# A change to a kernel

A Trainium2 kernel in raw Bass. Each change is traced through the code before it is run; then its result is given, and at the end why.

## The inputs

From the reference program:

~~~python
kernel_name = 'mk_vit_tower_d2_tok_img512_r4_68f498'
~~~

The reference program's inputs, by name, type and shape:

~~~text
x: float32 [64, 3, 64, 64]
L0_tok_W: float32 [128, 768]
L0_tok_b: float32 [128]
L0_attn_W_in: float32 [512, 128]
L0_attn_b_in: float32 [512]
L0_attn_W_out: float32 [128, 256]
L0_attn_b_out: float32 [128]
L0_ffn_Wg: float32 [128, 8]
L0_ffn_W1: float32 [8, 128, 128]
L0_ffn_b1: float32 [8, 128]
L0_ffn_W2: float32 [8, 128, 128]
L0_ffn_b2: float32 [8, 128]
L0_ffn_gamma: float32 [8, 128]
L0_ffn_beta: float32 [8, 128]
L1_attn_Wq: float32 [8, 128, 128]
L1_attn_bq: float32 [8, 128]
L1_attn_Wk: float32 [8, 128, 128]
L1_attn_bk: float32 [8, 128]
L1_attn_Wv: float32 [8, 128, 128]
L1_attn_bv: float32 [8, 128]
L1_attn_Wo: float32 [1024, 128]
L1_ffn_gate_w: float32 [8, 128]
L1_ffn_biases: float32 [8]
L1_ffn_w1: float32 [8, 128, 256]
L1_ffn_w3: float32 [8, 128, 256]
L1_ffn_w2: float32 [8, 256, 128]
L1_ffn_sw1: float32 [128, 256]
L1_ffn_sw3: float32 [128, 256]
L1_ffn_sw2: float32 [256, 128]
~~~

## The kernel

This version passes the check below. Parts that the changes do not touch are left out, as marked.

~~~python
import math
import concourse.bass as bass
from concourse import mybir
from contextlib import ExitStack
ALU = mybir.AluOpType
ACT = mybir.ActivationFunctionType
AX = mybir.AxisListType
F32 = mybir.dt.float32
F32R = mybir.dt.float32r
BF16 = mybir.dt.bfloat16
U32 = mybir.dt.uint32
I32 = mybir.dt.int32
P = 128
D = 128
TOK = 1024
NT = TOK // P
HALVES = 2
HT = NT // HALVES
HC = HT * P
SEQ = 16
KC = 6
HG = 2
E0 = 8
E1 = 9
NH = 8
# ... lines 26 to 31 left out
def build(nc, t, out):
    with ExitStack() as ctx:
        def sb(name, shape, dt=F32):
            return ctx.enter_context(nc.sbuf_tensor(name, shape, dt))
        def sem(name):
            return ctx.enter_context(nc.semaphore(name))
        bank = [ctx.enter_context(nc.psum_tensor(f"bank{i}", [P, 512], F32)) for i in range(8)]
        x_in = sb("x_in", [P, NT, KC, P])
        x_place = x_in[:, :, :, :].rearrange("p i c k -> p (i c k)")
# ... lines 41 to 45 left out
        att_b = smalls[:, 4:4 + 3 * NH].rearrange("p (a n) -> p a n", n=NH)
# ... lines 47 to 54 stand in the diff
        m0_gamma = sb("m0_gamma", [P, E0, D])
# ... lines 56 to 59 left out
        ones = sb("ones", [P, P])
# ... lines 61 to 72 left out
        gru_bn = sb("gru_bn", [P, HG])
        gru_bh = sb("gru_bh", [P, HG])
        GH = sb("GH", [P, NH, D], F32R)
        GL = sb("GL", [P, NH, D], F32R)
        U = sb("U", [P, NH, D])
        bqk = sb("bqk", [P, NH])
        att_small = sb("att_small", [P, 3 * NH])
        att_ob = sb("att_ob", [P, D])
        w1H = sb("w1H", [P, E0, P], F32R)
        w1L = sb("w1L", [P, E0, P], F32R)
        w2_mean = sb("w2_mean", [P, E0])
        w2c = sb("w2c", [P, E0, D])
# ... lines 85 to 91 left out
        w13 += [w[:, :].rearrange("p (a c) n -> p a c n", a=2) for w in (w1H, w1L, GH, GL)]
# ... lines 93 to 95 left out
        hb = sb("hb", [P, NT, D])
        stats = sb("stats", [P, NT, 6])
        mv = sb("mv", [P, NT, 2])
        ve = sb("ve", [P, NT])
        rstd = sb("rstd", [P, NT])
        nmean = sb("nmean", [P, NT])
        shift = sb("shift", [P, NT])
        xn = sb("xn", [P, HALVES, HT, D])
# ... lines 104 to 106 left out
        gru = sb("gru", [P, 4 * HG, HC])
        gf = gru[:, 0:HG]
# ... lines 109 to 115 stand in the diff
        score_q = sb("score_q", [P, 2, 2 * NH, BLK])
# ... lines 117 to 127 left out
        comb1 = sb("comb1", [P, E1, NT])
# ... lines 129 to 135 stand in the diff
        coef = sb("coef", [P, 2, HT])
# ... lines 137 to 142 left out
        smalls_ld = sem("smalls_ld")
# ... lines 144 to 146 left out
        att_vo_ld = sem("att_vo_ld")
# ... lines 148 to 153 left out
        gru_hb = sem("gru_hb")
# ... lines 155 to 158 left out
        act_step = sem("act_step")
        tok_mm = sem("tok_mm")
        tok_ev = sem("tok_ev")
# ... lines 162 to 164 left out
        xn_rdy = sem("xn_rdy")
# ... lines 166 to 169 left out
        gru_split = sem("gru_split")
# ... lines 171 to 176 stand in the diff
        der_mm = sem("der_mm")
        der_hi = sem("der_hi")
        der_lo = sem("der_lo")
        small_mm = sem("small_mm")
        small_ev = sem("small_ev")
        bqk_rdy = sem("bqk_rdy")
        b2_parts = sem("b2_parts")
        b2x_rdy = sem("b2x_rdy")
        w2c_rdy = sem("w2c_rdy")
# ... lines 186 to 199 left out
        cf_rdy = sem("cf_rdy")
# ... lines 201 to 207 stand in the diff
        q_mm = sem("q_mm")
# ... lines 209 to 218 left out
        av_mm = sem("av_mm")
        av_hb = sem("av_hb")
        av_ev = sem("av_ev")
# ... lines 222 to 233 left out
        def half(a, hf):
            return a[:, hf * HT:(hf + 1) * HT]
        def cols(hf):
# ... lines 237 to 246 stand in the diff
            if u == U1 - 1 and i >= 2:
# ... lines 248 to 250 left out
        def _(sp):
            sp.dma_start(tok_w[:], t["tok_w"]).then_inc(tok_ld, 16)
            for i in range(NT):
                if i >= AHEAD:
                    sp.wait_ge(x_ld[i - AHEAD], 16)
# ... lines 256 to 258 left out
            sp.wait_ge(x_ld[NT - AHEAD], 16)
            sp.dma_start(m0_w1[:], t["m0_w1"]).then_inc(w1_ld, 16)
            sp.wait_ge(x_ld[NT - 2], 16)
            for dst, name in ((wqT, "wqT"), (wkT, "wkT")):
                sp.dma_start(dst, t[name]).then_inc(att_qk_ld, 16)
            sp.dma_start(gru_wo[:], t["gru_wo"]).then_inc(gru_o_ld, 16)
            sp.dma_start(m0_w2[:], t["m0_w2"]).then_inc(w2_ld, 16)
            for dst, name in ((wvT, "wvT"), (wo, "wo")):
                sp.dma_start(dst, t[name]).then_inc(att_vo_ld, 16)
            sp.dma_start(m0_gamma[:], t["m0_gamma"].unsqueeze(0).broadcast_to([P, E0, D])).then_inc(gamma_ld, 16)
# ... lines 269 to 281 left out
        def _(g):
            steps = [0]
            def step(ins):
                steps[0] += 1
                ins.then_inc(pool_step, 1)
                g.wait_ge(pool_step, steps[0])
# ... lines 288 to 301 left out
            first, second = slice(0, SEQ), slice(SEQ, BLK)
# ... lines 303 to 307 left out
            def root(n, hf):
                g.wait_ge(ln_var, n + 1)
                g.tensor_tensor(half(rstd, hf), half(ve, hf), expo[:], ALU.pow).then_inc(ln_rstd, 1)
                if n in ON_ACT:
                    g.wait_ge(ln_rstd, n + 1)
                    g.tensor_tensor(half(shift, hf), half(nmean, hf), half(rstd, hf), ALU.mult).then_inc(ln_shift, 1)
            g.wait_ge(smalls_ld, 16)
            g.tensor_tensor(bqk[:], att_b[:, 0], att_b[:, 1], ALU.mult).then_inc(bqk_rdy, 1)
            g.wait_ge(gru_w_ld, 16)
            step(g.tensor_tensor(gruH[:], gru_w[:], zero[:].broadcast_to([P, 4 * P]), ALU.add))
            g.tensor_tensor(gruL[:], gru_w[:], gruH[:].bitcast(F32), ALU.subtract).then_inc(gru_split, 1)
            def split_w1(e):
                g.wait_ge(w1_ld, 16)
# ... lines 321 to 329 stand in the diff
                g.tensor_tensor(half(gw2, hf)[:, :, 2 - count:2],
                                base_e[:, 0:HT * count].rearrange("p (i k) -> p i k", k=count), tiles,
# ... lines 332 to 356 stand in the diff
                g.wait_ge(u_rdy, u + 1)
# ... lines 358 to 380 stand in the diff
                g.wait_ge(m1_ld, 16 * 2)
                if e in (4, 5):
                    g.wait_ge(h_mm, U0)
                if e in (6, 7):
                    g.wait_ge(q_mm, HALVES * NH)
                g.tensor_tensor(high, m1_w13[:, e], zero[:].unsqueeze(2).broadcast_to([P, 4, P]),
                                ALU.add).then_inc(w13_high, 1)
                g.wait_ge(w13_high, e + 1)
                g.tensor_tensor(low, m1_w13[:, e], high.bitcast(F32), ALU.subtract).then_inc(w13_rdy, 1)
            def att_bias(hf):
                g.wait_ge(small_ev, 2)
                g.tensor_tensor(half(hb, hf), half(h, hf), att_ob[:].unsqueeze(1).broadcast_to([P, HT, D]),
                                ALU.add).then_inc(av_hb, 1)
            g.wait_ge(xn_rdy, 6)
# ... lines 395 to 398 left out
            root(6, 0)
# ... lines 400 to 403 left out
        def _(act):
            act.dma_start(rows[:], t["rows"].unsqueeze(0).broadcast_to([P, 2 * D + E0])).then_inc(rows_ld, 16)
            act.dma_start(smalls[:], t["smalls"]).then_inc(smalls_ld, 16)
# ... lines 407 to 410 left out
            def high_part(n, hf):
                act.wait_ge(xt_mm, n + 1)
                act.activation(xH[:, cols(hf)], bank[7][:], ACT.Copy).then_inc(xh_rdy, 1)
            def normalise(n, hf):
                act.wait_ge(ln_shift, ON_ACT.index(n) + 1)
                if n >= 2:
                    act.wait_ge(xt_mm, n - 1)
                for i in range(HT):
                    ti = hf * HT + i
                    ins = act.activation(xn[:, hf, i], h[:, ti], ACT.Identity, bias=shift[:, ti:ti + 1],
                                         scale=rstd[:, ti:ti + 1])
                ins.then_inc(xn_rdy, 1)
            def whole(n, hf):
                act.wait_ge(xl_rdy, n + 1)
                act.activation(xT[:, cols(hf)], bank[7][:], ACT.Copy).then_inc(xt_rdy, 1)
            def gru_sigmoids(hf, c):
                act.wait_ge(gru_mm, HG * hf + c + 1)
                if hf:
                    act.wait_ge(gru_scan, c + 1)
# ... lines 430 to 469 stand in the diff
                if u >= 2:
                    act.wait_ge(y_mm, u - 1)
                act.activation(hid0[:, u % 2], bank[4 + u % 2][:], ACT.Relu,
                               bias=m0_b1[:, u % E0:u % E0 + 1]).then_inc(hid_rdy, 1)
            def square(u):
                act.wait_ge(y_mm, u + 1)
                if u:
                    act.wait_ge(ss_rdy, u)
                for i in range(HT):
                    ins = act.activation(sqy[:, i], y0(u)[:, i * D:(i + 1) * D], ACT.Square,
                                         accum_out=ss[:, u % 4, i:i + 1])
                ins.then_inc(ss_rdy, 1)
            def deviation(u):
                act.wait_ge(ss_rdy, u + 1)
                if u >= 4:
# ... lines 485 to 519 stand in the diff
                act.wait_ge(q_mm, NH * hf + i + 1)
                if i == 0 and hf:
                    act.wait_ge(s_mm, 2)
                act.activation(qT[:, i], bank[Q_BANKS[(NH * hf + i) % 3]][:], ACT.Identity,
                               bias=att_small[:, i:i + 1]).then_inc(q_ev, 1)
# ... lines 525 to 527 left out
            def z_out(hf, tp):
                for j in range(4):
                    n = 4 * (2 * hf + tp) + j
                    act.wait_ge(z_mm, n + 1)
# ... lines 532 to 538 stand in the diff
            high_part(5, 1)
# ... lines 540 to 568 left out
        def _(pe):
# ... lines 570 to 573 left out
            def transposes(n, hf):
                pe.wait_ge(xn_rdy, n + 1)
# ... lines 576 to 586 left out
            def tokens(i):
                pe.wait_ge(x_ld[i], 16)
                if i >= 2:
                    pe.wait_ge(tok_ev, i - 1)
# ... lines 591 to 594 left out
            def gru_in(hf):
                x_ready(hf)
                for c in range(HG):
                    if hf:
                        pe.wait_ge(gru_sig, c + 1)
                        pe.wait_ge(gru_cand, c + 1)
# ... lines 601 to 604 left out
            def gru_project(hf):
                pe.wait_ge(gru_scan, HG * (hf + 1))
                pe.wait_ge(gru_o_ld, 16)
                for i in range(HT):
                    dst = bank[7 if hf else 4][:]
                    for c in range(HG):
                        ins = pe.matmul(dst[:, i * D:(i + 1) * D], gh[hf][:, c, i * P:(i + 1) * P], gru_wo[:, c],
# ... lines 612 to 623 stand in the diff
                tokens(i)
            transposes(0, 0)
            tokens(NT - 2)
            pe.wait_ge(gru_split, 1)
# ... lines 628 to 651 stand in the diff
                    ins = pe.matmul(bank[6 if n == 2 else 7][:, i * E0:(i + 1) * E0], xT[:, i * P:(i + 1) * P], weights,
# ... lines 653 to 659 left out
                three(bank[4 + u % 2][:], w1H[:, e], w1L[:, e], xH[:, cols(hf)], xL[:, cols(hf)]).then_inc(h_mm, 1)
# ... lines 661 to 673 stand in the diff
                    ins = pe.matmul(y0(u)[:, i * D:(i + 1) * D], hid0[:, u % 2, i * P:(i + 1) * P], w2c[:, e],
                                    start=False, stop=i == HT - 1, skip_group_check=True)
                ins.then_inc(y_mm, 1)
# ... lines 677 to 683 stand in the diff
                    ins = pe.matmul(bank[6][0:E0, i * P:(i + 1) * P], comb0[:, :, hf * HT + i], ident[:],
                                    start=True, stop=True)
                ins.then_inc(gT_mm, 1)
            def betas(hf):
                pe.wait_ge(gT_ev, hf + 1)
                pe.wait_ge(beta_ld, 16)
                for i in range(HT):
                    ins = pe.matmul(bank[6][:, i * D:(i + 1) * D], gT[:, hf, i * P:(i + 1) * P], m0_beta[:],
                                    start=True, stop=True)
                ins.then_inc(beta_mm, 1)
# ... lines 694 to 705 stand in the diff
            for u in range(U0):
                w2_product(u)
                if u + 2 < U0:
# ... lines 709 to 711 left out
                if u == 1:
                    pe.wait_ge(xt_rdy, 1)
# ... lines 714 to 729 stand in the diff
                for i in heads:
# ... lines 731 to 733 left out
                    three(bank[Q_BANKS[n % 3]][:], GH[:, i], GL[:, i],
                          xH[:, cols(hf)], xL[:, cols(hf)]).then_inc(q_mm, 1)
            def r_project(hf):
                pe.wait_ge(xt_rdy, HALVES + hf + 1)
# ... lines 738 to 744 stand in the diff
                                    start=True, stop=True)
                ins.then_inc(r_mm, 1)
            def scores(hf, tp):
                pe.wait_ge(q_ev, NH * (hf + 1))
                if hf:
                    pe.wait_ge(s_ev, tp + 1)
                else:
                    pe.wait_ge(u_rdy, U0)
                for i in range(2):
                    for j in range(4):
                        c = (2 * tp + i) * P + BLK * j
                        tok = hf * HC + c
                        ins = pe.matmul(v3(bank[2 + tp][BLK * j:BLK * (j + 1), i * 256:(i + 1) * 256], BLK),
                                        xT[:, tok:tok + BLK], qT[:, :, c:c + BLK], start=True, stop=False,
                                        skip_group_check=True)
                    for j in range(4):
                        ins = pe.matmul(v3(bank[2 + tp][BLK * j:BLK * (j + 1), i * 256:(i + 1) * 256], BLK),
                                        own_img[:], other_img[:].unsqueeze(1).broadcast_to([P, NH, BLK]),
                                        start=False, stop=True, skip_group_check=True)
                ins.then_inc(s_mm, 1)
            def attend(hf, tp):
# ... lines 766 to 772 left out
                for i in range(2):
                    for j in range(4):
                        rows = slice(BLK * j, BLK * (j + 1))
                        ins = pe.matmul(bank[Z_BANKS[j]][:, i * NH * BLK:(i + 1) * NH * BLK], xn[rows, hf, 2 * tp + i],
# ... lines 777 to 780 left out
            def project(hf, i):
# ... lines 782 to 785 left out
                for n in range(NH):
                    ins = pe.matmul(dst[:, i * D:(i + 1) * D], zT[hf][:, n, i * P:(i + 1) * P], U[:, n],
# ... lines 788 to 800 stand in the diff
            attend(0, 0)
            scores(1, 0)
            scores(1, 1)
# ... lines 804 to 815 left out
            def w13_products(u):
                e, hf = u % E1, u // E1
                pe.wait_ge(w13_rdy, e + 1)
                high, low = w13[e]
                for c in range(2):
# ... lines 821 to 823 left out
                    three(bank[r][:], high[:, c], low[:, c], xH[:, cols(hf)], xL[:, cols(hf)]).then_inc(a_mm, 1)
# ... lines 825 to 843 left out
            pe.wait_ge(av_ev, 2 * HALVES)
# ... lines 845 to 858 left out
        def _(v):
            steps = [0]
            def step(ins):
# ... lines 862 to 910 stand in the diff
            v.wait_ge(consts, 1)
# ... lines 912 to 915 left out
            def tokens_out(i):
                v.wait_ge(tok_mm, i + 1)
# ... lines 918 to 928 stand in the diff
                step(v.tensor_scalar(b2_mean[:], b2_mean[:], 1.0 / D, None, ALU.mult))
                step(v.tensor_scalar(b2c[:], m0_b2[:], b2_mean[:], None, ALU.subtract))
                step(v.tensor_copy(b2H[:], b2c[:]))
                v.tensor_copy(b2p[0:LOW, :], b2H[0:LOW, :].bitcast(F32))
                v.tensor_tensor(b2p[LOW:2 * LOW, :], b2c[LOW:2 * LOW, :], b2H[LOW:2 * LOW, :].bitcast(F32),
                                ALU.subtract).then_inc(b2_parts, 1)
            def candidate(hf, c):
                v.wait_ge(gru_sig, HG * hf + c + 1)
                v.scalar_tensor_tensor(gs[:, c], bank[c][:], gru_bh[:, c:c + 1], gs[:, c],
                                       ALU.add, ALU.max).then_inc(gru_cand, 1)
# ... lines 939 to 965 stand in the diff
                idf, second_w = scratch(b, 136, 2), scratch(b, 144, E0)
                one, cb = half(eq, hf), half(first_w, hf)
                step(v.tensor_copy(idf, half(idx, hf)[:, :, 0:2]))
                step(v.tensor_tensor(one, half(iota8, hf), idf[:, :, 0:1].broadcast_to([P, HT, E0]), ALU.is_equal))
                step(v.tensor_tensor(cb, one, w[:, :, 0:1].broadcast_to([P, HT, E0]), ALU.mult))
                step(v.tensor_tensor(one, half(iota8, hf), idf[:, :, 1:2].broadcast_to([P, HT, E0]), ALU.is_equal))
                step(v.tensor_tensor(second_w, one, w[:, :, 1:2].broadcast_to([P, HT, E0]), ALU.mult))
                return v.tensor_tensor(out_comb, cb.rearrange("p i e -> p e i"),
                                       second_w.rearrange("p i e -> p e i"), ALU.add)
            def two_best(hf):
                v.wait_ge(gate_mm, hf + 1)
                lg = v3(bank[6 + hf][:, hf * HT * E0:(hf + 1) * HT * E0], E0)
# ... lines 978 to 980 left out
                v.tensor_tensor(half(gwt, hf)[:, :, 0:1], half(top, hf)[:, :, 1:2], half(top, hf)[:, :, 0:1],
                                ALU.subtract).then_inc(gate_dif, 1)
# ... lines 983 to 986 left out
            def gates(hf):
                v.wait_ge(gate_exp, hf + 1)
                w = scratch(3, 128, 2)
                step(v.tensor_scalar(w[:, :, 0], half(gw2, hf)[:, :, 1], 1.0, None, ALU.add))
                step(v.reciprocal(w[:, :, 0], w[:, :, 0]))
# ... lines 992 to 1003 stand in the diff
                v.reciprocal(inv[:, k], sd[:, u % 4]).then_inc(inv_rdy, 1)
                v.wait_ge(inv_rdy, u + 1)
                v.tensor_tensor(coef[:, k], inv[:, k], comb0[:, e, hf * HT:(hf + 1) * HT], ALU.mult).then_inc(cf_rdy, 1)
                v.wait_ge(cf_rdy, u + 1)
                if u >= 2:
                    v.wait_ge(added, u - 1)
# ... lines 1010 to 1052 stand in the diff
                                ALU.add).then_inc(r_ev, 1)
                v.wait_ge(r_ev, hf + 1)
            def less_maximum(hf, tp, meanwhile=None):
# ... lines 1056 to 1060 left out
                if meanwhile:
                    meanwhile()
# ... lines 1063 to 1065 left out
                step(v.tensor_tensor(row[:, 0], row[:, 0], r, ALU.add))
                step(v.tensor_tensor(row[:, 1], row[:, 0], r, ALU.subtract))
                v.tensor_tensor(score_q[:, tp], score_q[:, tp], row[:, 1].unsqueeze(2).broadcast_to([P, 2 * NH, BLK]),
                                ALU.subtract).then_inc(s_sub, 1)
            def probabilities(hf, tp):
                m = 2 * hf + tp
                v.wait_ge(s_exp, m + 1)
                step(v.tensor_reduce(row[:, 2], score_q[:, tp], AX.X, ALU.add))
                step(v.reciprocal(row[:, 3], row[:, 2]))
                step(v.tensor_tensor(score_q[:, tp], score_q[:, tp],
                                     row[:, 3].unsqueeze(2).broadcast_to([P, 2 * NH, BLK]), ALU.mult))
                if hf:
# ... lines 1078 to 1084 stand in the diff
            query_constants(1)
            probabilities(0, 1)
            less_maximum(1, 0)
# ... lines 1088 to 1097 stand in the diff
                    v.wait_ge(silu_rdy, q + 1)
# ... lines 1099 to 1101 left out
                    v.tensor_tensor(hid1[:, u % 2, c], sa[:, r], bank[3 + r][:], ALU.mult).then_inc(hid1_rdy, 1)
            def accumulate(u):
# ... lines 1104 to 1106 left out
                for i in range(HT):
# ... lines 1108 to 1111 left out
                    ti = hf * HT + i
                    ins = v.scalar_tensor_tensor(h[:, ti], y1(u, i)[:, i * D:(i + 1) * D], comb1[:, e, ti:ti + 1],
                                                 h[:, ti], ALU.mult, ALU.add)
# ... lines 1115 to 1117 left out
            def biased_best(hf):
# ... lines 1119 to 1126 left out
                v.tensor_scalar(half(gwt, hf), half(top, hf)[:, :, 0:2], -1.0, None, ALU.mult).then_inc(gate_dif, 1)
# ... lines 1128 to 1159 left out
def kernel(**inputs):
    import numpy as np
    import concourse.bacc as bacc
    from concourse.bass_utils import run_bass_kernel_spmd
    a = {k: np.asarray(v) for k, v in inputs.items()}
    B = a["x"].shape[0]
    x = a["x"].reshape(B, 3, 4, 16, 4, 16).transpose(1, 3, 5, 0, 2, 4).reshape(KC, P, NT, P).transpose(2, 1, 0, 3)
    host = {
        "x": x,
        "tok_w": a["L0_tok_W"].T.reshape(KC, P, D).transpose(1, 0, 2),
        "rows": np.concatenate([a["L0_tok_b"], a["L0_attn_b_out"], a["L1_ffn_biases"]]),
        "smalls": np.concatenate([a["L0_attn_b_in"].reshape(4, P).T, a["L1_attn_bq"].T, a["L1_attn_bk"].T,
                                  a["L1_attn_bv"].T, a["L0_ffn_Wg"], a["L0_ffn_b1"].T, a["L1_ffn_gate_w"].T], axis=1),
# ... lines 1173 to 1179 stand in the diff
        "m0_w2": a["L0_ffn_W2"].transpose(1, 0, 2),
# ... lines 1181 to 1183 left out
        "m1_w13": np.concatenate([np.concatenate([a["L1_ffn_sw1"][None], a["L1_ffn_w1"]]),
                                  np.concatenate([a["L1_ffn_sw3"][None], a["L1_ffn_w3"]])],
                                 axis=2).transpose(1, 0, 2).reshape(D, E1, 4, P),
        "m1_w2": np.concatenate([a["L1_ffn_sw2"][None], a["L1_ffn_w2"]]).reshape(E1, 2, P, D).transpose(2, 0, 1, 3),
# ... lines 1188 to 1190 left out
    for name, value in host.items():
        arrays[f"in_{name}"] = np.ascontiguousarray(value)
# ... lines 1193 to 1196 left out
    return r.results[0]["out"].reshape(B, SEQ, D)
~~~

## The check

Each version is built for the chip and then run in the instruction-level simulator with its race detector on. The run must end, and the outputs must be finite and agree with the reference within bounds. A version can fail by a data race, a semaphore race, a deadlock, NaN or inf, wrong values, a read of memory that it has not written, or a refusal by the build. The simulator fills memory that was never written with NaN and refuses most reads of bytes that still belong to an earlier tile.

## Change 1, to the kernel above

~~~diff
--- before.py
+++ after.py
@@ -47,8 +47,10 @@
         m0_gate, m0_b1, m1_gate = (smalls[:, 4 + 3 * NH + i * E0:4 + 3 * NH + (i + 1) * E0] for i in range(3))
         gru_w = sb("gru_w", [P, 4 * P])
         gru_wo = sb("gru_wo", [P, HG, D])
-        att_w = sb("att_w", [P, 4, NH, D])
-        wkT, wvT, wo, wqT = (att_w[:, i] for i in range(4))
+        att_w = sb("att_w", [P, 4 * NH * D + NH])
+        wkT = att_w[:, 0:NH * (D + 1)].rearrange("p (n d) -> p n d", d=D + 1)
+        wvT, wo, wqT = (att_w[:, i * NH * D + NH:(i + 1) * NH * D + NH].rearrange("p (n d) -> p n d", d=D)
+                        for i in range(1, 4))
         m0_w1 = sb("m0_w1", [P, E0, P])
         m0_w2 = sb("m0_w2", [P, E0, D])
         m0_b2 = sb("m0_b2", [B2_ROWS, D])
@@ -109,7 +111,7 @@
         gz = gru[:, HG:2 * HG]
         gs = gru[:, 2 * HG:3 * HG]
         gh = [gru[:, 3 * HG:4 * HG], x_place[:, 6 * HC:(6 + HG) * HC].rearrange("p (a c) -> p a c", c=HC)]
-        qT = att_w[:, :, :, :].rearrange("p a n d -> p (a n d)").rearrange("p (n c) -> p n c", c=HC)
+        qT = att_w[:, 0:NH * HC].rearrange("p (n c) -> p n c", c=HC)
         zT = [x_place[:, 0:NH * HC].rearrange("p (n c) -> p n c", c=HC), gru[:]]
         rr = sb("rr", [P, HALVES, HT, NH])
         pT = sb("pT", [P, 2, 2 * NH, BLK])
@@ -129,7 +131,7 @@
         hid0 = x_place[:, 0:2 * HC].rearrange("p (a c) -> p a c", c=HC)
         gT = x_place[0:E0, 2 * HC:4 * HC].rearrange("p (a c) -> p a c", c=HC)
         uu = x_place[:, 4 * HC:6 * HC].rearrange("p (a i d) -> p a i d", a=2, d=D)
-        der_all = [x_place[:, (8 + i) * HC:(9 + i) * HC].rearrange("p (a d) -> p a d", d=D) for i in range(2)]
+        der_all = x_place[:, 8 * HC:10 * HC].rearrange("p (a d) -> p a d", d=D)
         sqy = sb("sqy", [P, HT, D])
         ss = sb("ss", [P, 4, HT])
         sd = sb("sd", [P, 4, HT])
@@ -171,6 +173,7 @@
         gru_mm = sem("gru_mm")
         gru_sig = sem("gru_sig")
         gru_cand = sem("gru_cand")
+        gru_prod = sem("gru_prod")
         gru_scan = sem("gru_scan")
         gru_out = sem("gru_out")
         gru_ev = sem("gru_ev")
@@ -201,7 +204,6 @@
         u_rdy = sem("u_rdy")
         added = sem("added")
         h_done = sem("h_done")
-        bt_rdy = sem("bt_rdy")
         gT_mm = sem("gT_mm")
         gT_ev = sem("gT_ev")
         beta_mm = sem("beta_mm")
@@ -237,10 +239,12 @@
             return slice(hf * HC, (hf + 1) * HC)
         def v3(ap, n):
             return ap.rearrange("p (a b) -> p a b", b=n)
-        DERIVED, AHEAD = 2, 3
+        AHEAD = 3
         Q_BANKS, Z_BANKS = (4, 5, 1), (4, 5, 6, 7)
         U0, U1 = HALVES * E0, HALVES * E1
-        ON_ACT = (0, 1, 2, 3, 7)
+        ON_ACT = (1, 7)
+        BETA_UNITS = (5, 14)
+        G_HEADS, U_HEADS = ((0, 3), (3, 6), (6, 8)), ((0, 4), (4, 8))
         def y0(u):
             return bank[u % 3]
         def y1(u, i):
@@ -321,9 +325,18 @@
                 g.tensor_tensor(w1H[:, e], m0_w1[:, e], zero[:].broadcast_to([P, P]), ALU.add).then_inc(w1_high, 1)
                 g.wait_ge(w1_high, e + 1)
                 g.tensor_tensor(w1L[:, e], m0_w1[:, e], w1H[:, e].bitcast(F32), ALU.subtract).then_inc(w1_rdy, 1)
-            def derived_low(i, high, low):
-                g.wait_ge(der_hi, i + 1)
-                g.tensor_tensor(low, der_all[i], high.bitcast(F32), ALU.subtract).then_inc(der_lo, 1)
+            def derived_low(n0, n1, batches):
+                g.wait_ge(der_hi, batches)
+                g.tensor_tensor(GL[:, n0:n1], der_all[:, n0:n1], GH[:, n0:n1].bitcast(F32),
+                                ALU.subtract).then_inc(der_lo, 1)
+            def product(c):
+                g.wait_ge(gru_cand, HG + c + 1)
+                g.tensor_tensor(gz[:, c], gz[:, c], gs[:, c], ALU.mult).then_inc(gru_prod, 1)
+            def centre_w2(e0, e1):
+                g.wait_ge(act_step, 1)
+                g.tensor_tensor(w2c[:, e0:e1], m0_w2[:, e0:e1],
+                                w2_mean[:, e0:e1].unsqueeze(2).broadcast_to([P, e1 - e0, D]),
+                                ALU.add).then_inc(w2c_rdy, 1)
             def gate_power(n, hf, count):
                 g.wait_ge(gate_dif, n + 1)
                 tiles = half(gwt, hf)[:, :, 0:count]
@@ -332,25 +345,32 @@
                                 ALU.pow).then_inc(gate_exp, 1)
             def gru_bias(hf):
                 g.wait_ge(rows_ld, 16)
-                g.wait_ge(xn_rdy, hf + 1)
+                g.wait_ge(tok_ev, HT * (hf + 1))
                 g.tensor_tensor(half(hb, hf), half(h, hf), gru_bo.unsqueeze(1).broadcast_to([P, HT, D]),
                                 ALU.add).then_inc(gru_hb, 1)
             root(0, 0)
             gru_bias(0)
-            split_w1(0)
-            root(1, 1)
-            split_w1(1)
-            split_w1(2)
-            root(2, 0)
-            gru_bias(1)
             g.wait_ge(b2_parts, 1)
             g.tensor_tensor(b2x[:], b2p[:].unsqueeze(1).broadcast_to([B2_ROWS, E0, D]),
                             pick[:].unsqueeze(2).broadcast_to([B2_ROWS, E0, D]), ALU.mult).then_inc(b2x_rdy, 1)
-            for e in range(3, E0):
-                split_w1(e)
-            derived_low(0, GH[:, 0:4], GL[:, 0:4])
+            split_w1(0)
+            split_w1(1)
+            root(1, 1)
+            split_w1(2)
+            split_w1(3)
+            gru_bias(1)
+            split_w1(4)
+            split_w1(5)
+            split_w1(6)
+            root(2, 0)
+            product(0)
+            centre_w2(0, 4)
+            centre_w2(4, 8)
+            product(1)
+            split_w1(7)
             gate_power(0, 0, 1)
-            derived_low(1, GH[:, 4:8], GL[:, 4:8])
+            derived_low(0, 4, 2)
+            derived_low(4, 8, 3)
             root(3, 1)
             def add_unit(u):
                 hf = u // E0
@@ -358,23 +378,14 @@
                 if u % E0:
                     g.wait_ge(added, u)
                 g.tensor_tensor(half(h, hf), half(h, hf), uu[:, u % 2], ALU.add).then_inc(added, 1)
-            def add_betas(hf, after):
-                g.wait_ge(bt_rdy, hf + 1)
-                g.wait_ge(added, after)
-                g.tensor_tensor(half(h, hf), half(h, hf), half(hb, hf), ALU.add).then_inc(h_done, 1)
-            for u in range(6):
+            for u in range(7):
                 add_unit(u)
             gate_power(1, 1, 1)
-            add_betas(0, 6)
-            g.wait_ge(h_done, 1)
-            for u in range(6, 9):
+            add_unit(7)
+            add_unit(8)
+            root(4, 0)
+            for u in range(9, U0 - 1):
                 add_unit(u)
-            root(4, 0)
-            for u in range(9, 14):
-                add_unit(u)
-            add_betas(1, 14)
-            g.wait_ge(h_done, 2)
-            add_unit(14)
             root(5, 1)
             def split_w13(e):
                 high, low = w13[e]
@@ -430,40 +441,45 @@
                 act.activation(gf[:, c], bank[2 + c][:], ACT.Sigmoid, bias=gru_bn[:, c:c + 1], scale=-1.0)
                 act.activation(gz[:, c], bank[2 + c][:], ACT.Sigmoid, bias=gru_b[:, 2 + c:3 + c])
                 act.activation(gs[:, c], bank[c][:], ACT.Sigmoid, bias=gru_b[:, c:c + 1]).then_inc(gru_sig, 1)
-            def derived_out(i, high):
+            def products_out(i):
+                n0, n1 = G_HEADS[i]
+                src = bank[6 - i % 2][:, 0:(n1 - n0) * (D + 1)].rearrange("p (n d) -> p n d", d=D + 1)
                 act.wait_ge(der_mm, i + 1)
-                ins = act.activation(high, v3(bank[5 + i % 2][:], D), ACT.Copy)
-                if i < DERIVED:
-                    ins = act.activation(der_all[i], v3(bank[5 + i % 2][:], D), ACT.Copy)
-                ins.then_inc(der_hi, 1)
+                act.activation(GH[:, n0:n1], src[:, :, 0:D], ACT.Copy)
+                act.activation(der_all[:, n0:n1], src[:, :, 0:D], ACT.Copy)
+                act.activation(att_small[:, NH + n0:NH + n1], src[:, :, D], ACT.Copy).then_inc(der_hi, 1)
+            def outputs_out(i):
+                n0, n1 = U_HEADS[i]
+                act.wait_ge(der_mm, 3 + i + 1)
+                act.activation(U[:, n0:n1], v3(bank[5 + i][:], D), ACT.Copy).then_inc(der_hi, 1)
             def w2_mean_of(e):
                 return act.activation(w2c[:, e], m0_w2[:, e], ACT.Copy, scale=-1.0 / D, accum_out=w2_mean[:, e:e + 1])
-            def w2_centre(e):
-                act.activation(w2c[:, e], m0_w2[:, e], ACT.Identity, bias=w2_mean[:, e:e + 1]).then_inc(w2c_rdy, 1)
+            def gates_out(hf):
+                act.wait_ge(gT_mm, hf + 1)
+                act.activation(gT[:, hf], bank[6][0:E0, :], ACT.Copy).then_inc(gT_ev, 1)
             act.preload_act_table(ACT.Sigmoid)
-            normalise(0, 0)
             high_part(0, 0)
             act.wait_ge(smalls_ld, 16)
             act.wait_ge(dve_step, 1)
             gru_sigmoids(0, 0)
             gru_sigmoids(0, 1)
-            derived_out(0, GH[:, 0:4])
+            products_out(0)
             normalise(1, 1)
-            derived_out(1, GH[:, 4:8])
-            act.wait_ge(small_mm, 2)
-            act.activation(att_small[:, 0:NH], bank[7][:, 0:NH], ACT.Copy).then_inc(small_ev, 1)
-            act.activation(att_ob[:], bank[7][:, D:2 * D], ACT.Copy).then_inc(small_ev, 1)
             high_part(1, 1)
+            products_out(1)
+            act.wait_ge(small_mm, 1)
+            act.activation(att_small[:, 0:NH], bank[2][:, 0:NH], ACT.Copy)
+            act.activation(att_small[:, 2 * NH:3 * NH], bank[2][:, NH:2 * NH], ACT.Copy).then_inc(small_ev, 1)
+            products_out(2)
             act.wait_ge(w2_ld, 16)
             for e in range(E0):
                 ins = w2_mean_of(e)
             ins.then_inc(act_step, 1)
-            derived_out(2, U[:, 0:4])
-            derived_out(3, U[:, 4:8])
             gru_sigmoids(1, 0)
-            normalise(2, 0)
             gru_sigmoids(1, 1)
+            outputs_out(0)
             high_part(2, 0)
+            outputs_out(1)
             whole(2, 0)
             def relu(u):
                 act.wait_ge(h_mm, u + 1)
@@ -485,35 +501,24 @@
                     act.wait_ge(u_rdy, u - 3)
                 act.activation(sd[:, u % 4], ss[:, u % 4], ACT.Sqrt, scale=1.0 / D,
                                bias=eps_c[:, 0:1]).then_inc(sd_rdy, 1)
-            act.wait_ge(act_step, 1)
             relu(0)
-            w2_centre(0)
             relu(1)
-            w2_centre(1)
-            act.wait_ge(small_mm, 3)
-            act.activation(att_small[:, NH:3 * NH], bank[2][:, 0:2 * NH], ACT.Copy).then_inc(small_ev, 1)
+            act.wait_ge(small_mm, 2)
+            act.activation(att_ob[:], bank[2][:, D:2 * D], ACT.Copy).then_inc(small_ev, 1)
             act.preload_act_table(ACT.Sqrt)
-            square(0)
-            w2_centre(2)
-            relu(2)
-            square(1)
-            w2_centre(3)
             for u in range(U0):
+                square(u)
                 deviation(u)
-                if u + 3 < U0:
-                    relu(u + 3)
-                if u == 3:
+                if u + 2 < U0:
+                    relu(u + 2)
+                if u in (2, 11):
+                    gates_out(u // E0)
+                if u == 4:
                     high_part(3, 1)
-                if u == 4:
+                if u == 5:
                     whole(3, 1)
-                if u == 12:
+                if u == 13:
                     high_part(4, 0)
-                if u + 2 < U0:
-                    square(u + 2)
-                if u + 4 < E0:
-                    w2_centre(u + 4)
-                if u == 1:
-                    normalise(3, 1)
                 if u == 14:
                     whole(4, 0)
             def q_out(hf, i):
@@ -532,7 +537,6 @@
                     act.activation(zT[hf].rearrange("p n (i j q) -> p i n j q", j=4, q=BLK)[:, 2 * tp:2 * tp + 2, :, j],
                                    bank[Z_BANKS[j]][:].rearrange("p (i n q) -> p i n q", n=NH, q=BLK),
                                    ACT.Copy).then_inc(z_ev, 1)
-            act.wait_ge(small_ev, 3)
             for i in range(NH):
                 q_out(0, i)
             act.preload_act_table(ACT.Exp)
@@ -612,12 +616,19 @@
                                         start=c == 0, stop=c == HG - 1)
                     if i % 2:
                         ins.then_inc(gru_out, 1)
-            def derive(i, left, right):
+            def head_products(i):
+                n0, n1 = G_HEADS[i]
                 if i >= 2:
                     pe.wait_ge(der_hi, i - 1)
-                for k in range(4):
-                    n = 4 * (i % 2) + k
-                    ins = pe.matmul(bank[5 + i % 2][:, k * D:(k + 1) * D], left[:, n], right[:, n],
+                for n in range(n0, n1):
+                    ins = pe.matmul(bank[6 - i % 2][:, (n - n0) * (D + 1):(n - n0 + 1) * (D + 1)], wqT[:, n], wkT[:, n],
+                                    start=True, stop=True)
+                ins.then_inc(der_mm, 1)
+            def head_outputs(i):
+                n0, n1 = U_HEADS[i]
+                pe.wait_ge(der_hi, 2 + i)
+                for n in range(n0, n1):
+                    ins = pe.matmul(bank[5 + i][:, (n - n0) * D:(n - n0 + 1) * D], wvT[:, n], wo[:, n],
                                     start=True, stop=True)
                 ins.then_inc(der_mm, 1)
             for i in range(NT - 2):
@@ -628,24 +639,23 @@
             gru_in(0)
             tokens(NT - 1)
             pe.wait_ge(att_qk_ld, 16 * 2)
+            head_products(0)
+            pe.wait_ge(smalls_ld, 16)
+            pe.wait_ge(gru_sig, 1)
+            for n in range(NH):
+                pe.matmul(bank[2][:, n:n + 1], wkT[:, n, 0:D], att_b[:, 0, n:n + 1], start=True, stop=True)
+            pe.wait_ge(bqk_rdy, 1)
+            pe.matmul(bank[2][:, NH:2 * NH], ones[:], bqk[:], start=True, stop=True).then_inc(small_mm, 1)
             pe.wait_ge(tok_ev, NT)
-            derive(0, wqT, wkT)
-            pe.wait_ge(smalls_ld, 16)
-            for n in range(NH):
-                ins = pe.matmul(bank[7][:, n:n + 1], wkT[:, n], att_b[:, 0, n:n + 1], start=True, stop=True)
-            ins.then_inc(small_mm, 1)
-            derive(1, wqT, wkT)
-            pe.wait_ge(att_vo_ld, 16 * 2)
-            for n in range(NH):
-                ins = pe.matmul(bank[7][:, D:2 * D], att_b[:, 2, n:n + 1].broadcast_to([P, P]), wo[:, n],
-                                start=n == 0, stop=n == NH - 1)
-            ins.then_inc(small_mm, 1)
-            pe.wait_ge(small_ev, 2)
+            head_products(1)
+            head_products(2)
             transposes(1, 1)
             gru_project(0)
-            derive(2, wvT, wo)
-            derive(3, wvT, wo)
+            pe.wait_ge(small_ev, 1)
             gru_in(1)
+            pe.wait_ge(att_vo_ld, 16 * 2)
+            head_outputs(0)
+            head_outputs(1)
             def logits(n, hf, weights):
                 pe.wait_ge(xt_rdy, n - 1)
                 for i in range(hf * HT, (hf + 1) * HT):
@@ -661,13 +671,13 @@
             def w2_product(u):
                 e = u % E0
                 pe.wait_ge(hid_rdy, u + 1)
-                pe.wait_ge(w2c_rdy, e + 1)
+                pe.wait_ge(w2c_rdy, 1 + e // 4)
                 if u >= 3:
                     pe.wait_ge(u_rdy, u - 2)
                 else:
                     pe.wait_ge(gru_cand, min(HG + 1 + u, 2 * HG))
                     if u == 2:
-                        pe.wait_ge(small_ev, 3)
+                        pe.wait_ge(small_ev, 2)
                 pe.matmul(v3(y0(u)[:], D), ones_r[:], b2x[:, e:e + 1].broadcast_to([B2_ROWS, HT, D]),
                           start=True, stop=False, skip_group_check=True)
                 for i in range(HT):
@@ -677,7 +687,7 @@
             def gates_across(hf):
                 pe.wait_ge(comb_rdy, hf + 1)
                 if hf:
-                    pe.wait_ge(bt_rdy, hf)
+                    pe.wait_ge(u_rdy, BETA_UNITS[0] + 1)
                 else:
                     pe.wait_ge(gate_ev, 1)
                 for i in range(HT):
@@ -694,12 +704,12 @@
             transposes(2, 0)
             pe.wait_ge(gru_sig, HG + 1)
             for n in range(NH):
-                pe.matmul(bank[2][:, n:n + 1], wqT[:, n], att_b[:, 1, n:n + 1], start=True, stop=True)
-            pe.wait_ge(bqk_rdy, 1)
-            pe.matmul(bank[2][:, NH:2 * NH], ones[:], bqk[:], start=True, stop=True).then_inc(small_mm, 1)
+                ins = pe.matmul(bank[2][:, D:2 * D], att_b[:, 2, n:n + 1].broadcast_to([P, P]), wo[:, n],
+                                start=n == 0, stop=n == NH - 1)
+            ins.then_inc(small_mm, 1)
             x_ready(2)
             w1_product(0)
-            pe.wait_ge(der_hi, 4)
+            pe.wait_ge(der_hi, 5)
             logits(2, 0, m0_gate)
             w1_product(1)
             pe.wait_ge(b2x_rdy, 1)
@@ -714,16 +724,18 @@
                     gru_project(1)
                 if u == 2:
                     gates_across(0)
+                if u == 3:
+                    betas(0)
                 if u == 4:
-                    betas(0)
                     pe.wait_ge(gru_ev, 2 * HALVES)
                     transposes(3, 1)
                 if u == 6:
                     logits(3, 1, m0_gate)
-                if u == 10:
+                if u == 11:
                     gates_across(1)
+                if u == 12:
+                    betas(1)
                 if u == 13:
-                    betas(1)
                     pe.wait_ge(gate_ev, 2)
                     transposes(4, 0)
             def q_project(hf, heads):
@@ -738,7 +750,7 @@
                 if hf:
                     pe.wait_ge(r_ev, hf)
                 else:
-                    pe.wait_ge(bt_rdy, 2)
+                    pe.wait_ge(u_rdy, BETA_UNITS[1] + 1)
                 for i in range(HT):
                     tok = (hf * HT + i) * P
                     ins = pe.matmul(bank[6][:, i * NH:(i + 1) * NH], xT[:, tok:tok + P], att_small[:, NH:2 * NH],
@@ -788,13 +800,13 @@
                                     start=n == 0, stop=n == NH - 1)
                 ins.then_inc(av_mm, 1)
             x_ready(4)
-            pe.wait_ge(der_lo, DERIVED)
+            pe.wait_ge(der_lo, 2)
             pe.wait_ge(u_rdy, U0 - 2)
             q_project(0, range(NH))
             r_project(0)
             scores(0, 0)
+            scores(0, 1)
             transposes(5, 1)
-            scores(0, 1)
             x_ready(5)
             q_project(1, range(NH))
             r_project(1)
@@ -862,49 +874,54 @@
                 steps[0] += 1
                 ins.then_inc(dve_step, 1)
                 v.wait_ge(dve_step, steps[0])
-            def variances(hf):
-                v.tensor_scalar(half(nmean, hf), half(mv, hf)[:, :, 0], -1.0, None, ALU.mult)
+            def variances(n, hf):
+                if n in ON_ACT:
+                    v.tensor_scalar(half(nmean, hf), half(mv, hf)[:, :, 0], -1.0, None, ALU.mult)
                 v.tensor_scalar(half(ve, hf), half(mv, hf)[:, :, 1], EPS, None, ALU.add).then_inc(ln_var, 1)
-            def half_stats(hf):
+            def half_stats(n, hf):
                 for i in range(hf * HT, (hf + 1) * HT):
                     ins = v.bn_stats(stats[:, i], h[:, i])
                 step(ins)
+                aggregate(n, hf)
+            def aggregate(n, hf):
                 for i in range(hf * HT, (hf + 1) * HT):
                     ins = v.bn_aggr(mv[:, i], stats[:, i])
                 step(ins)
-                variances(hf)
-            def normalise(n, hf):
+                variances(n, hf)
+            def normalise(n, hf, private=None):
                 v.wait_ge(ln_rstd, n + 1)
                 if n >= 2:
                     v.wait_ge(xt_mm, n - 1)
+                if private:
+                    rs = private[:, 384:384 + HT]
+                    step(v.tensor_copy(rs, half(rstd, hf)))
                 for i in range(HT):
                     ti = hf * HT + i
-                    ins = v.tensor_scalar(xn[:, hf, i], h[:, ti], mv[:, ti, 0:1], rstd[:, ti:ti + 1],
-                                          ALU.subtract, ALU.mult)
+                    if private:
+                        ins = v.scalar_tensor_tensor(xn[:, hf, i], h[:, ti], mv[:, ti, 0:1],
+                                                     rs[:, i:i + 1].broadcast_to([P, D]), ALU.subtract, ALU.mult)
+                    else:
+                        ins = v.tensor_scalar(xn[:, hf, i], h[:, ti], mv[:, ti, 0:1], rstd[:, ti:ti + 1],
+                                              ALU.subtract, ALU.mult)
                 ins.then_inc(xn_rdy, 1)
             def low_part(n, hf):
                 v.wait_ge(xh_rdy, n + 1)
                 v.tensor_tensor(xL[:, cols(hf)], bank[7][:], xH[:, cols(hf)].bitcast(F32),
                                 ALU.subtract).then_inc(xl_rdy, 1)
-            def residual(hf, banks, made, per_two, biased, taken, meanwhile=None):
+            def residual(n, hf, banks, made, per_two, biased, taken):
                 for i in range(0, HT, 2):
-                    n = (hf * HT + i) // 2
+                    pair = (hf * HT + i) // 2
                     tiles = slice(hf * HT + i, hf * HT + i + 2)
-                    v.wait_ge(made, per_two * (n + 2 if banks[0] is banks[1] and i == 0 else n + 1))
+                    v.wait_ge(made, per_two * (pair + 2 if banks[0] is banks[1] and i == 0 else pair + 1))
                     if biased:
                         v.wait_ge(biased, hf + 1)
                     v.tensor_tensor(h[:, tiles], v3(banks[i // 2][:, i * D:(i + 2) * D], D), hb[:, tiles],
                                     ALU.add).then_inc(taken, 1)
-                    v.wait_ge(taken, n + 1)
+                    v.wait_ge(taken, pair + 1)
                     for k in range(hf * HT + i, hf * HT + i + 2):
                         ins = v.bn_stats(stats[:, k], h[:, k])
                     step(ins)
-                    if meanwhile and i == 0:
-                        meanwhile()
-                for i in range(hf * HT, (hf + 1) * HT):
-                    ins = v.bn_aggr(mv[:, i], stats[:, i])
-                step(ins)
-                variances(hf)
+                aggregate(n, hf)
             v.wait_ge(smalls_ld, 16)
             step(v.tensor_scalar(gru_bn[:], gru_b[:, 2:4], -1.0, None, ALU.mult))
             step(v.tensor_scalar(gru_bh[:], gru_b[:, 0:2], 0.5, None, ALU.add))
@@ -918,11 +935,6 @@
                 v.tensor_tensor(h[:, i], bank[4 + i % 2][:, 0:D], tok_b, ALU.add).then_inc(tok_ev, 1)
                 v.wait_ge(tok_ev, i + 1)
                 step(v.bn_stats(stats[:, i], h[:, i]))
-            def aggregate(hf):
-                for i in range(hf * HT, (hf + 1) * HT):
-                    ins = v.bn_aggr(mv[:, i], stats[:, i])
-                step(ins)
-                variances(hf)
             def centred_b2():
                 v.wait_ge(m0_b2_ld, 16 * 2)
                 step(v.tensor_reduce(b2_mean[:], m0_b2[:], AX.X, ALU.add))
@@ -939,27 +951,34 @@
             def scan(hf, c):
                 v.wait_ge(gru_cand, HG * hf + c + 1)
                 v.memset(gf[:, c].rearrange("p (b s) -> p b s", s=SEQ)[:, :, 0:1], 0.0)
-                step(v.tensor_tensor(gz[:, c], gz[:, c], gs[:, c], ALU.mult))
+                if hf:
+                    v.wait_ge(gru_prod, c + 1)
+                else:
+                    step(v.tensor_tensor(gz[:, c], gz[:, c], gs[:, c], ALU.mult))
                 v.tensor_tensor_scan(gh[hf][:, c], gf[:, c], gz[:, c], 0.0, ALU.mult, ALU.add).then_inc(gru_scan, 1)
             for i in range(NT):
                 if i == NT - 2:
                     low_part(0, 0)
                 if i == NT - 1:
                     candidate(0, 0)
-                    scan(0, 0)
                 tokens_out(i)
                 if i == 0:
                     centred_b2()
                 if i == HT - 1:
-                    aggregate(0)
-            aggregate(1)
+                    aggregate(0, 0)
+                if i == HT:
+                    normalise(0, 0)
+            aggregate(1, 1)
+            scan(0, 0)
             candidate(0, 1)
             scan(0, 1)
             low_part(1, 1)
-            residual(0, [bank[4], bank[4]], gru_out, 1, gru_hb, gru_ev)
+            residual(2, 0, [bank[4], bank[4]], gru_out, 1, gru_hb, gru_ev)
             candidate(1, 0)
+            normalise(2, 0)
             low_part(2, 0)
             scan(1, 0)
+            candidate(1, 1)
             def scratch(b, at, n):
                 return v3(bank[b][:, at:at + HT * n], n)
             def combine(hf, b, w, out_comb):
@@ -992,12 +1011,6 @@
                 step(v.tensor_tensor(w[:, :, 1], half(gw2, hf)[:, :, 1], w[:, :, 0], ALU.mult))
                 combine(hf, 3, w, comb0[:, :, hf * HT:(hf + 1) * HT]).then_inc(comb_rdy, 1)
                 v.wait_ge(comb_rdy, hf + 1)
-            def gates_out(hf):
-                v.wait_ge(gT_mm, hf + 1)
-                v.tensor_copy(gT[:, hf], bank[6][0:E0, :]).then_inc(gT_ev, 1)
-            def betas_out(hf):
-                v.wait_ge(beta_mm, hf + 1)
-                v.tensor_copy(half(hb, hf), v3(bank[6][:], D)).then_inc(bt_rdy, 1)
             def weigh(u):
                 e, hf, k = u % E0, u // E0, u % 2
                 v.wait_ge(sd_rdy, u + 1)
@@ -1010,43 +1023,42 @@
                 for i in range(HT):
                     ins = v.scalar_tensor_tensor(uu[:, k, i], y0(u)[:, i * D:(i + 1) * D], coef[:, k, i:i + 1],
                                                  m0_gamma[:, e], ALU.mult, ALU.mult)
+                if u in BETA_UNITS:
+                    step(ins)
+                    v.wait_ge(beta_mm, hf + 1)
+                    ins = v.tensor_tensor(uu[:, k], v3(bank[6][:], D), uu[:, k], ALU.add)
                 ins.then_inc(u_rdy, 1)
             two_best(0)
-            candidate(1, 1)
             scan(1, 1)
             gates(0)
             v.wait_ge(gamma_ld, 16)
-            v.wait_ge(small_ev, 3)
             for u in range(U0):
                 weigh(u)
                 if u == 0:
-                    residual(1, [bank[7], bank[7]], gru_out, 1, gru_hb, gru_ev)
+                    residual(3, 1, [bank[7], bank[7]], gru_out, 1, gru_hb, gru_ev)
                 if u == 1:
-                    gates_out(0)
+                    normalise(3, 1, bank[3])
                 if u == 3:
                     low_part(3, 1)
-                if u == 4:
-                    betas_out(0)
-                if u == 5:
+                if u == 6:
                     two_best(1)
-                if u == 6:
+                if u == 7:
                     gates(1)
                 if u == 8:
                     v.wait_ge(added, E0)
-                    half_stats(0)
+                    half_stats(4, 0)
                 if u == 10:
-                    normalise(4, 0)
-                    gates_out(1)
+                    normalise(4, 0, bank[3])
                 if u == 13:
                     low_part(4, 0)
-                    betas_out(1)
             v.wait_ge(added, U0 - 1)
             v.wait_ge(u_rdy, U0)
             v.tensor_tensor(half(h, 1), half(h, 1), uu[:, (U0 - 1) % 2], ALU.add).then_inc(h_done, 1)
-            v.wait_ge(h_done, 3)
-            half_stats(1)
+            v.wait_ge(h_done, 1)
+            half_stats(5, 1)
             def query_constants(hf):
-                v.wait_ge(small_ev, 3)
+                v.wait_ge(der_hi, 5)
+                v.wait_ge(small_ev, 2)
                 v.wait_ge(r_mm, hf + 1)
                 v.tensor_tensor(rr[:, hf], v3(bank[6][:, 0:HT * NH], NH),
                                 att_small[:, 2 * NH:3 * NH].unsqueeze(1).broadcast_to([P, HT, NH]),
@@ -1078,7 +1090,7 @@
                     v.wait_ge(z_mm, 4 * (tp + 1))
                 v.transpose(pT[:, tp].rearrange("p n b -> p (n b)"),
                             score_q[:, tp].rearrange("p n b -> p (n b)")).then_inc(pt_rdy, 1)
-            normalise(5, 1)
+            normalise(5, 1, bank[0])
             less_maximum(0, 0, lambda: low_part(5, 1))
             less_maximum(0, 1)
             probabilities(0, 0)
@@ -1088,10 +1100,10 @@
             less_maximum(1, 1)
             probabilities(1, 0)
             probabilities(1, 1)
-            residual(0, [bank[1], bank[1]], av_mm, 2, av_hb, av_ev)
-            normalise(6, 0)
+            residual(6, 0, [bank[1], bank[1]], av_mm, 2, av_hb, av_ev)
+            normalise(6, 0, bank[0])
             low_part(6, 0)
-            residual(1, [bank[2], bank[6]], av_mm, 2, av_hb, av_ev)
+            residual(7, 1, [bank[2], bank[6]], av_mm, 2, av_hb, av_ev)
             def gated(u, chunks=range(2)):
                 for c in chunks:
                     q, r = 2 * u + c, (2 * u + c) % 3
@@ -1173,7 +1185,7 @@
         "gru_w": a["L0_attn_W_in"].T,
         "gru_wo": a["L0_attn_W_out"].T.reshape(HG, P, D).transpose(1, 0, 2),
         "wqT": a["L1_attn_Wq"].transpose(2, 0, 1),
-        "wkT": a["L1_attn_Wk"].transpose(2, 0, 1),
+        "wkT": np.concatenate([a["L1_attn_Wk"].transpose(2, 0, 1), a["L1_attn_bk"].T[:, :, None]], axis=2),
         "wvT": a["L1_attn_Wv"].transpose(2, 0, 1),
         "wo": a["L1_attn_Wo"].reshape(NH, P, D).transpose(1, 0, 2),
         "m0_w1": a["L0_ffn_W1"].transpose(1, 0, 2),
~~~

### Trace

1. Hunks in order.
 - `att_w` becomes flat, 4·8·128+8 columns. `wkT` gains a 129th column per head; `qT` and `der_all` are re-sliced.
 - Semaphore `gru_prod` is added and `bt_rdy` removed. `ON_ACT` shrinks to (1, 7).
 - Pool gains `product` and `centre_w2`, loses `add_betas`, and splits the heads at 4.
 - ACT gains `products_out`, `outputs_out` and `gates_out`; its unit loop is reordered.
 - PE gains `head_products` (banks 6, 5, 6) and `head_outputs` (5, 6). The small matmuls move to bank 2, and the gate, beta and score order changes.
 - DVE takes more `normalise` calls, some with a PSUM copy of rstd, and adds the betas inside `weigh`.
 - The host appends bk to `wkT`.

2. Layout of `att_w`. `wkT` spans 0:1032. The next slice starts at 1·1024+8 = 1032 and the last ends at 4104, which is the width. `qT` covers 0:4096. It is written by `q_out` after `q_mm`, and every PE read of the weights is issued earlier on PE, whose matmuls complete in program order. Growth is 32 bytes per partition; the total cannot be formed from the printed lines.

3. Host shape: `Wk.transpose(2,0,1)` is [P,8,128] and `bk.T[:, :, None]` is [P,8,1], so axis 2 gives 129. Column 128 of `wqT[:, n]`ᵀ·`wkT[:, n]` is Wq·bk, which the removed bank-2 loop computed. `products_out` puts it in `att_small[:, NH+n]`, where `r_project` reads it. Bank 2's 0:8 goes to `att_small` 0:8 and 8:16 to 16:24, matching the old meaning.

4. Head banks. Three heads take 387 columns, inside 512.
 - i=0 uses bank 6, which no token uses (`bank[4 + i % 2]`).
 - i=1 uses bank 5, after `tok_ev` NT.
 - i=2 reuses 6 after `der_hi` 1.
 - `head_outputs(0)` takes bank 5 after `der_hi` 2, and (1) takes bank 6 after `der_hi` 3. The logits in bank 6 wait for `der_hi` 5.

 The ACT reads use the same `6 - i % 2`, and then `5 + i`.

5. Does `der_all` overwrite live x? Columns 4096..5119 hold parts of tokens 5 and 6. `products_out(0)` waits for `der_mm` 1, issued after `tokens(NT - 1)`, so those reads are over. `derived_low(0,4,2)` needs heads 0-3, which batches 0 and 1 provide; (4,8,3) needs batch 2. Counts agree, and PE waits for `der_lo` 2.

6. Bank 2. The small matmuls wait for `gru_sig` 1, raised by the sigmoid that follows those reading bank 2. `gru_in(1)` waits for `small_ev` 1. The output bias at columns D:2D waits for `gru_sig` 3. `w2_product(2)`, which writes bank 2, waits for `small_ev` 2. Closed at each reuse.

7. The removed `act.wait_ge(small_ev, 3)` guarded the `att_small` bias on ACT itself. PE waits for `small_ev` 1 and later raises `q_mm`, which `q_out` waits on, so the order survives through PE. `query_constants` waits for `der_hi` 5 and `small_ev` 2. `att_bias` waits for `small_ev` 2, now the increment of `att_ob`.

8. Could the moved GRU work form a cycle?
 - Pool's `product(0)` needs `gru_cand` 3, from DVE after ACT's `gru_sigmoids(1, 0)`.
 - `centre_w2` needs `act_step` 1, which ACT raises before that sigmoid.
 - `product(1)` needs `gru_cand` 4. DVE reaches it after `scan(1, 0)`, which needs only `gru_prod` 1.
 - DVE's `low_part(2, 0)` in between needs PE's `transposes(2, 0)`, hence `xn_rdy` 3. DVE's own `normalise(2, 0)`, placed before it, supplies that.
 - `head_outputs` needs only `der_hi` 2 and 3.

 No edge returns.

9. `xn_rdy` has two incrementing engines. n=0 is on DVE; ACT's n=1 needs `ln_shift` 1, from `root(1, 1)` after DVE's second `ln_var`, later in DVE's FIFO. DVE's n=2 follows a wait on `gru_sig` 3, raised by ACT after n=1. The increments are ordered. `nmean` is skipped only where no shift is computed.

10. Private rstd. `scalar_tensor_tensor` takes h from SBUF, a pointer scalar from `mv` and one PSUM input. The Trainium skill on PSUM allows VectorE one tensor input there, with 4-byte writes; F32 satisfies it. Columns 384:388 miss the scratch, which ends at 144+32. Bank 3's last sigmoid read is covered by `candidate(1, 1)` waiting for `gru_sig` 4. Its next PE write, `scores(0, 1)`, follows the `u_rdy` U0 wait in `scores(0, 0)`. Bank 0 at n=5 follows `weigh(15)`, the last reader of `y0`. The copy is stepped before it is read.

11. Beta path.
 - At PE u=2 `gates_across(0)` gives `gT_mm` 1.
 - ACT copies at u=2 after `relu(4)`, whose `h_mm` 5 PE issued in the same trip before the gates.
 - At u=3 `betas(0)` waits for `gT_ev` 1, and `weigh(5)` waits for `beta_mm` 1.
 - `gates_across(1)` at u=11 waits for `u_rdy` 6, so bank 6 has been read.
 - `betas(1)` at 12 feeds `weigh(14)`, and `r_project(0)` waits for `u_rdy` 15.

 The in-place `uu` add follows `step(ins)`, so its input has landed. Beta enters once per half.

12. Other loop waits.
 - DVE's `low_part(3, 1)` after u=3 needs ACT at u=4, which needs `y_mm` 5. PE's u=4 needs `u_rdy` 2.
 - `two_best(1)` after u=6 needs `logits(3, 1)` at PE u=6, whose `xt_rdy` comes from ACT u=5.
 - Pool's `gate_power(1, 1, 1)` follows `add_unit(6)`, and `weigh(7)` waits for `added` 6, so neither blocks the other.
 - `root(4, 0)` needs `half_stats(4, 0)`, which needs `added` 8, raised by `add_unit(7)` before it.
 - Pool adds units 0..14, so `added` ends at 15 = U0 - 1, as DVE waits.
 - `h_done` falls to one increment, and the printed wait now asks for 1.

13. `centre_w2` computes m0_w2 + w2_mean, with the mean scaled by -1/D, so it centres. Two increments serve `1 + e // 4`, values 1 and 2. ACT's dump into `w2c` ends before `act_step`.

14. Does `scores(0, 1)` before `transposes(5, 1)` starve DVE? DVE's `low_part(5, 1)` waits for ACT's high part after the transposes. PE's added predecessor needs only `q_ev` 8 and `u_rdy` 16, both already waited on in `scores(0, 0)`.

15. Nothing found fails. The riskiest new access is the beta add reading bank 6 inside `weigh`, closed by `v.wait_ge(beta_mm, hf + 1)` on one side and `pe.wait_ge(u_rdy, BETA_UNITS[0] + 1)` on the other. The forecast is a pass, with residual doubt about unseen lines.

Verdict before the run: it passes the check (chance of passing: 80 in 100).

### Result

The version failed with a data race.

~~~text
RaceCondition: Single-core race (core 0)
READ(gru) without proper synchronization with prior op WRITE(gru) which is DVE instruction #69, but this READ is only synchronized with DVE instructions through #67.
Prior Instruction I-2079 : DVE Memset wait:S[gru_cand]>=3 out=[dt.float32@gru_set:[[4096, 128], [16, 32]]] mode=Const constant=0 
Current Instruction I-2081 : DVE TensorScalarPtr wait:S[gru_prod]>=1 out=[dt.float32@x_in_set+3072:[[6144, 128], [1, 512]]] in=[dt.float32@gru_set:[[4096, 128], [1, 512]], 0, dt.float32@gru_set+1024:[[4096, 128], [1, 512]]] op0=AluOpType.mult reverse0=False op1=AluOpType.add reverse1=False apply_transpose=False is_tensor_scalar_addr=False is_scalar_tensor_tensor=True is_tensor_tensor_scan=True negate_second_output=False  update:S[gru_scan]++1
~~~

## Trying a fix

The message names two DVE instructions. The prior one, #69, is the Memset that waits for `gru_cand` 3 and zeroes every sixteenth element of `gf`. The current one is the scan of `scan(1, 0)`, which reads 512 elements of `gf` and waits for `gru_prod` 1; it is synchronized with DVE only through #67. The Pool product waits for `gru_cand` 3, which `candidate(1, 0)` raises before the memset, so `gru_prod` proves nothing about the memset. Formerly `step(v.tensor_tensor(gz[:, c], ...))` ran after the memset on DVE, and its wait covered both. The change keeps that step only under `else:` and puts `v.wait_ge(gru_prod, c + 1)` in the `if hf:` branch. A repair can make DVE wait for the memset's own completion there. Stepping it inside `scan` keeps the product on Pool and mends `scan(1, 1)`, which has the same slip.

~~~diff
--- before.py
+++ after.py
@@ -951,6 +951,7 @@
             def scan(hf, c):
                 v.wait_ge(gru_cand, HG * hf + c + 1)
-                v.memset(gf[:, c].rearrange("p (b s) -> p b s", s=SEQ)[:, :, 0:1], 0.0)
+                cleared = v.memset(gf[:, c].rearrange("p (b s) -> p b s", s=SEQ)[:, :, 0:1], 0.0)
                 if hf:
+                    step(cleared)
                     v.wait_ge(gru_prod, c + 1)
                 else:
~~~

Both second-half scans now follow a wait on their memset's completion as well as on the Pool product. The first half keeps its old order. `step` counts its own calls, so later DVE waits stay matched, and the printed ACT wait asks only for `dve_step` 1. The memset needs nothing new, so no cycle arises. The remaining risk is a second fault later in the unit loop, the private rstd copies or unseen lines, which the first race hid. Chance of passing: 82 in 100.

The patched version passed the check.

The pass confirms that the added wait closes the reported pair and that no other fault stops the patched version in the simulator; it was not run on a chip. The patch cures the fault. It adds no order beyond what the scan needs and keeps the product on Pool, so no part of the change is given up. The same line serves `scan(1, 1)`; no other printed place needs mending.

## Why change 1 failed

The rule that decides the case is in the message, and the Trainium skill on VectorE agrees: the drain does not make a same-engine read after write safe. Before the change, the `dve_step` increment and wait on the product protected the read, because the memset came earlier on the same in-order engine.

Chip: no DVE instruction lies between the two, and the skill measured stale reads in such adjacent pairs. Whether these strided columns would be read stale is not run: the scan reaches the later ones only after sixteen or more elements, and the first is multiplied by the initial 0.0.

The trace in hindsight. Step 8 is where the pair was missed. It states that `scan(1, 0)` "needs only `gru_prod` 1" and looked at the moved product solely as a possible cycle. The scan also needs the memset to `gf` just before it. The `step(...)` taken out of the hf branch was never listed with the order it gave, and no step asked which wait now covers the memset.

The printed `scan` hunk was enough to show it: the memset there carries no increment, and `product(c)` has one wait, `g.wait_ge(gru_cand, HG + c + 1)`. Step 8's finding that no cycle arises is borne out by the pass of the patched version, and step 15's choice of the beta add as the riskiest access was misplaced.

To carry over. When an operation with its completion wait moves to another engine, list every earlier write on the old engine which that wait also covered. A wait on the new engine's semaphore covers only that engine's own work up to the increment and what that work had waited for, so a neighbouring same-engine DVE write and read still need a wait that covers the write.
